# Normalising the fp16 query and key parts by the largest query and key weights, with a measured softmax scale

A Trainium2 kernel in raw Bass, reviewed for correctness before it was run.

## The reference

~~~python
import numpy as np
import jax
import jax.numpy as jnp
def _softmax(x, axis=-1):
    return jax.nn.softmax(x, axis=axis)
def _gelu(x):
    return jax.nn.gelu(x, approximate=True)
def _silu(x):
    return jax.nn.silu(x)
def _sigmoid(x):
    return jax.nn.sigmoid(x)
def _layernorm(x, axis=-1, eps=1e-05):
    m = jnp.mean(x, axis=axis, keepdims=True)
    v = jnp.var(x, axis=axis, keepdims=True)
    return (x - m) / jnp.sqrt(v + eps)
def _scatter_add(tgt, idx, src, axis=0):
    return tgt.at[idx].add(src)
def _segment_sum(src, seg, n):
    return jax.ops.segment_sum(src, seg, n)
kernel_name = 'mk_macaron_d1_jaxref_r8_9536fc'
def setup_inputs(seed: int=0):
    np.random.seed(seed)
    _w = jnp.asarray
    def _L0_attn_setup():
        import jax, jax.numpy as jnp
        import numpy as np
        B, T, D, S = (8, 512, 256, 128)
        def _layernorm(x, gamma, beta, eps=1e-05):
            mu = jnp.mean(x, axis=-1, keepdims=True)
            var = jnp.var(x, axis=-1, keepdims=True)
            return (x - mu) * jax.lax.rsqrt(var + eps) * gamma + beta
        key = jax.random.key(seed)
        ks = jax.random.split(key, 9)
        sd = 0.02
        return {'x': jax.random.normal(ks[0], (B, T, D), dtype=jnp.float32), 'gamma': jnp.ones((D,), dtype=jnp.float32), 'beta': jnp.zeros((D,), dtype=jnp.float32), 'W_in': jax.random.normal(ks[1], (D, 3 * S), dtype=jnp.float32) * sd, 'b_in': jnp.zeros((3 * S,), dtype=jnp.float32), 'W_out': jax.random.normal(ks[2], (S, D), dtype=jnp.float32) * sd, 'b_out': jnp.zeros((D,), dtype=jnp.float32), 'W_skip': jax.random.normal(ks[3], (D, D), dtype=jnp.float32) * sd, 'b_skip': jnp.zeros((D,), dtype=jnp.float32)}
    _L0_attn_in = _L0_attn_setup()
    def _L0_ffn_setup():
        import jax, jax.numpy as jnp
        import numpy as np
        import math
        N_EMBD = 256
        N_HEAD = 16
        HEAD_DIM = N_EMBD // N_HEAD
        B, T = (2, 256)
        key = jax.random.key(seed)
        k1, k2, k3 = jax.random.split(key, 3)
        x = jax.random.normal(k1, (B, T, N_EMBD), dtype=jnp.float32)
        W_gate = jax.random.normal(k2, (N_HEAD, N_EMBD), dtype=jnp.float32) * 0.02
        W_qkv = jax.random.normal(k3, (3 * N_EMBD, N_EMBD), dtype=jnp.float32) * 0.02
        return {'x': x, 'W_gate': W_gate, 'W_qkv': W_qkv}
    _L0_ffn_in = _L0_ffn_setup()
    _d = {'L0_attn_x': _L0_attn_in['x'], 'L0_attn_gamma': _L0_attn_in['gamma'], 'L0_attn_beta': _L0_attn_in['beta'], 'L0_attn_W_in': _L0_attn_in['W_in'], 'L0_attn_b_in': _L0_attn_in['b_in'], 'L0_attn_W_out': _L0_attn_in['W_out'], 'L0_attn_b_out': _L0_attn_in['b_out'], 'L0_attn_W_skip': _L0_attn_in['W_skip'], 'L0_attn_b_skip': _L0_attn_in['b_skip'], 'L0_ffn_W_gate': _L0_ffn_in['W_gate'], 'L0_ffn_W_qkv': _L0_ffn_in['W_qkv']}
    _x0 = _d['L0_attn_x']
    _d['L0_attn_x'] = jax.random.normal(jax.random.fold_in(jax.random.key(seed), 1), (1, 2048, 256), dtype=_x0.dtype)
    del _x0
    return _d
def reference(L0_attn_x, L0_attn_gamma, L0_attn_beta, L0_attn_W_in, L0_attn_b_in, L0_attn_W_out, L0_attn_b_out, L0_attn_W_skip, L0_attn_b_skip, L0_ffn_W_gate, L0_ffn_W_qkv):
    def _L0_attn_ref(x, gamma, beta, W_in, b_in, W_out, b_out, W_skip, b_skip):
        import jax, jax.numpy as jnp
        import numpy as np
        B, T, D, S = (8, 512, 256, 128)
        def _layernorm(x, gamma, beta, eps=1e-05):
            mu = jnp.mean(x, axis=-1, keepdims=True)
            var = jnp.var(x, axis=-1, keepdims=True)
            return (x - mu) * jax.lax.rsqrt(var + eps) * gamma + beta
        u = _layernorm(x, gamma, beta)
        gates = jnp.einsum('btd,de->bte', u, W_in) + b_in
        S_ = W_out.shape[0]
        delta, b_proj, c_proj = (gates[..., :S_], gates[..., S_:2 * S_], gates[..., 2 * S_:])
        alpha = jax.nn.sigmoid(delta)
        tc = jnp.tanh(c_proj)
        def step(h, inp):
            a_t, b_t, tc_t = inp
            h = (1.0 - a_t) * h + a_t * b_t
            return (h, h * tc_t)
        h0 = jnp.zeros((x.shape[0], S_), dtype=x.dtype)
        _, y = jax.lax.scan(step, h0, (alpha.transpose(1, 0, 2), b_proj.transpose(1, 0, 2), tc.transpose(1, 0, 2)))
        y = y.transpose(1, 0, 2)
        out = jnp.einsum('bts,sd->btd', y, W_out) + b_out
        out = out + jnp.einsum('btd,de->bte', x, W_skip) + b_skip
        return out
    def _L0_ffn_ref(x, W_gate, W_qkv):
        import jax, jax.numpy as jnp
        import numpy as np
        import math
        N_EMBD = 256
        N_HEAD = 16
        HEAD_DIM = N_EMBD // N_HEAD
        B, T = (2, 256)
        Bb, Tt, C = x.shape
        H, hd = (N_HEAD, HEAD_DIM)
        gating = jax.nn.softmax(x @ W_gate.T, axis=-1)
        idx = jnp.argmax(gating, axis=-1)
        indicator = jax.nn.one_hot(idx, H, dtype=gating.dtype)
        top1_val = jnp.max(gating, axis=-1, keepdims=True)
        gating_top1 = indicator * top1_val
        qkv = x @ W_qkv.T
        q, k, v = jnp.split(qkv, 3, axis=-1)
        k = k.reshape(Bb, Tt, H, hd)
        v = v.reshape(Bb, Tt, H, hd)
        k_shared = jnp.einsum('bth,bthd->btd', indicator, k)
        v_shared = jnp.einsum('bth,bthd->btd', gating_top1, v)
        q = q.reshape(Bb, Tt, H, hd).transpose(0, 2, 1, 3)
        att = jnp.einsum('bhqd,bkd->bhqk', q, k_shared) * (1.0 / math.sqrt(hd))
        causal = jnp.tril(jnp.ones((Tt, Tt), dtype=bool))
        att = jnp.where(causal[None, None, :, :], att, -jnp.inf)
        att = jax.nn.softmax(att, axis=-1)
        y = jnp.einsum('bhqk,bkd->bhqd', att, v_shared)
        y = y.transpose(0, 2, 1, 3).reshape(Bb, Tt, C)
        return y
    x = L0_attn_x
    x = x + 0.5 * _L0_ffn_ref(_layernorm(x, axis=-1), L0_ffn_W_gate, L0_ffn_W_qkv)
    x = x + _L0_attn_ref(_layernorm(x, axis=-1), L0_attn_gamma, L0_attn_beta, L0_attn_W_in, L0_attn_b_in, L0_attn_W_out, L0_attn_b_out, L0_attn_W_skip, L0_attn_b_skip)
    x = x + 0.5 * _L0_ffn_ref(_layernorm(x, axis=-1), L0_ffn_W_gate, L0_ffn_W_qkv)
    return x
_drawn_inputs = setup_inputs
def setup_inputs(seed=0):
    import zlib
    import numpy as np
    out = dict(_drawn_inputs(seed))
    spreads = {'L0_attn_gamma': (1.0, 0.6),
     'L0_attn_beta': (0.0, 0.8),
     'L0_attn_b_in': (0.0, 0.8),
     'L0_attn_b_out': (0.0, 0.1),
     'L0_attn_b_skip': (0.0, 0.1)}
    factors = {'L0_attn_W_in': 3.771,
     'L0_attn_W_out': 3.696,
     'L0_ffn_W_gate': 4.967,
     'L0_ffn_W_qkv': 4.142}
    for name, (base, spread) in spreads.items():
        noise = np.random.default_rng([zlib.crc32(name.encode()), seed]).standard_normal(out[name].shape)
        drawn = base * np.exp(spread * noise) if base else spread * noise
        out[name] = jnp.asarray(drawn.astype(out[name].dtype))
    for name, factor in factors.items():
        out[name] = (out[name] * factor).astype(out[name].dtype)
    return out
~~~

## The kernel before

This version passed the check below.

Parts that the change does not touch are left out, as marked.

~~~python
import concourse.bass as bass
from concourse import mybir
from contextlib import ExitStack
T = 2048
D = 256
H = 16
HD = D // H
S = 128
P = 128
EPS = 1e-5
NT = T // P
QW = 512
NCH = T // QW
TC = QW // P
GH = 4
NG = H // GH
DC = D // P
VW = 32
RING = 3
NB = 4
LAG = 3
DIAG_BUFS = 4
WARM_UP = 5
SCALE = 1.0 / HD ** 0.5
LOWEST = -3e38
HALF = P // 2
Q_PART = (0, 0, 1)
K_PART = (0, 1, 0)
KX = HD * len(Q_PART)
M_SCALE = 256.0
ROWS_X = [slice(HALF * par, HALF * par + KX) for par in range(2)]
ROWS_M = [slice(HALF * par + KX, HALF * par + KX + 2) for par in range(2)]
ROWS_XM = [slice(HALF * par, HALF * par + KX + 2) for par in range(2)]
# ... lines 34 to 37 left out
UNITS = [(0, c, g) for c in range(NCH) for g in range(NG)] \
    + [(1, c, g) for c in (1, 2, 3, 0) for g in range(NG)]
STEPS = [(u, j) for u, (_, c, _) in enumerate(UNITS) for j in range(key_tiles(c))]
FIRST = [next(s for s, (v, _) in enumerate(STEPS) if v == u) for u in range(len(UNITS))]
LAST = [max(s for s, (v, _) in enumerate(STEPS) if v == u) for u in range(len(UNITS))]
# ... lines 43 to 62 left out
BANKS = [max_banks(c) for c in range(NCH)]
def on_diagonal(e):
    return e[0] == "max" and BANKS[UNITS[e[1]][1]][e[2]][0] == "diag"
def prepare(l, c):
    return [("stats", l, c), ("norm", l, c), ("turn", l, c, 0), ("turn", l, c, 1), ("gate", l, c), ("pick", l, c),
            ("q", l, c, 0), ("kv", l, c, 0), ("choose", l, c, 0), ("qout", l, c, 0), ("q", l, c, 1),
            ("kv", l, c, 1), ("choose", l, c, 1), ("qin", l, c, 0), ("qout", l, c, 1),
            ("kv", l, c, 2), ("choose", l, c, 2), ("kv", l, c, 3), ("choose", l, c, 3), ("qin", l, c, 1),
            ("kpack", l, c), ("keys", l, c)]
def branch(c):
    return [("stats", 2, c), ("norm", 2, c), ("turn", 2, c, 0), ("turn", 2, c, 1), ("gates", c, 0), ("gates", c, 2),
            ("gates", c, 1), ("scan", c), ("skip", c, 0), ("skip", c, 1), ("rec", c, 0), ("rec", c, 1), ("add", c)]
FIRST_WORK = [("weights", r) for r in range(6)] + [("wgate",)] + prepare(0, 0)
SIDE_WORK = [(-9, 9, prepare(0, 1)), (9, 9, [("bias",)]), (9, 27, prepare(0, 2)), (39, 47, prepare(0, 3)),
             (47, 68, branch(0)), (68, 80, prepare(1, 0)), (99, 124, branch(1)), (124, 132, prepare(1, 1)),
             (132, 138, branch(2)), (138, 155, prepare(1, 2)), (189, 199, branch(3)), (201, 201, prepare(1, 3))]
SIDE = [(a + (b - a) * n / len(work), e) for a, b, work in SIDE_WORK for n, e in enumerate(work)]
SIDE_KINDS = {e[0] for e in FIRST_WORK} | {e[0] for _, e in SIDE}
RINGED = {"weights", "wgate", "bias", "turn", "gate", "kv", "q", "keys", "gates", "skip", "rec", "fin", "row", "max"}
WEIGHT = {
    "weights": (300, [("ACT", 400)]), "wgate": (150, [("ACT", 200)]), "bias": (400, [("DVE", 200)]),
    "stats": (0, [("DVE", 2200), ("POOL", 1500)]), "norm": (0, [("ACT", 2300)]), "turn": (800, [("ACT", 600)]),
    "gate": (2800, [("DVE", 500), ("ACT", 250)]), "pick": (0, [("DVE", 1500)]),
    "kv": (1900, [("DVE", 690)]), "choose": (0, [("DVE", 1020)]), "q": (1900, [("ACT", 600), ("DVE", 690)]),
    "qout": (0, []), "qin": (0, []), "kpack": (0, [("ACT", 700), ("POOL", 350)]), "keys": (350, [("ACT", 600)]), "gates": (1900, [("ACT", 690)]), "scan": (0, [("DVE", 1300), ("POOL", 1300)]),
    "skip": (1900, [("ACT", 950)]), "rec": (1000, [("DVE", 700)]), "add": (0, [("POOL", 2400)]),
    "oev": (0, [("ACT", 600)]), "fin": (800, [("DVE", 750), ("POOL", 750)]), "out": (0, []),
    "join": (0, [("DVE", 700)]), "fold": (0, [("DVE", 1150)]), "row": (250, [("ACT", 260)]),
}
HANDOFF, TURN_MODE, ROW_TRIP, QUERY_TRIP, MASK = 60, 110, 2500, 8000, 1100
SAME_MODE, MAXIMA_FIRST = 300, 2000
def width(s):
    u, j = STEPS[s]
    return QW - P * key_tile(UNITS[u][1], j)[1]
def weights(e, past):
    if e[0] == "qk":
        return 0.437 * width(e[1]), "rows", [("ACT", 200 + 1.504 * width(e[1]))]
# ... lines 100 to 211 left out
ORDER = weave()
NO, RING_NO, KIND_COUNT = {}, {}, {}
# ... lines 214 to 226 left out
RING_USERS = [_e for _e in ORDER if _e[0] in RINGED]
DIAGONAL = [j < TC for _, j in STEPS]
DIAGONAL_BEFORE = [sum(DIAGONAL[:s]) for s in range(len(STEPS))]
DIAG_BANKS = [_e for _e in ORDER if on_diagonal(_e)]
DIAG_NO = {_e: _n for _n, _e in enumerate(DIAG_BANKS)}
TURNS = [_e for _e in ORDER if _e[0] == "turn" and _e[3] == DC - 1]
def filled(e):
    return RING_NO[e] + 1
def prep_no(l, c):
# ... lines 236 to 238 left out
def macaron_block(nc, x, gamma, beta, w_in, b_in, w_out, b_out, w_skip, b_skip, w_gate, w_qkv, out):
    f32, f16 = mybir.dt.float32, mybir.dt.float16
    ALU, ACT, AX = mybir.AluOpType, mybir.ActivationFunctionType, mybir.AxisListType.X
    q_scratch = nc.dram_tensor("q_scratch", (2 * NCH, 2, DC, P, QW), f16, kind="Internal").ap()
    ctx = ExitStack()
    with ctx:
        def sb(name, shape, dt=f32):
            return ctx.enter_context(nc.sbuf_tensor(name, shape, dt))
        def pb(name, shape, dt=f32):
            return ctx.enter_context(nc.psum_tensor(name, shape, dt))
        def sem(name):
            return ctx.enter_context(nc.semaphore(name))
# ... lines 251 to 258 left out
        gamma_c = sb("gamma_c", [P, DC])
        beta_c = sb("beta_c", [P, DC])
        b_in_c = sb("b_in_c", [P, 3])
        b_gate = sb("b_gate", [P, 3])
        b_half = sb("b_half", [P, 1])
        b_out_r = sb("b_out_r", [P, D])
        b_skip_r = sb("b_skip_r", [P, D])
        b_sum = b_out_r
        ident = sb("ident", [P, P])
        ident_h = sb("ident_h", [P, P], f16)
        half = sb("half", [P, 2 * TC])
        rank = sb("rank", [P, TC, H])
        stats = sb("stats", [P, TC, 6])
        mv = sb("mv", [P, TC, 2])
        var = sb("var", [P, TC])
        var2 = sb("var2", [P, TC])
        r1 = sb("r1", [P, TC])
        r2 = sb("r2", [P, TC])
        rstd = sb("rstd", [P, TC])
        shift = sb("shift", [P, TC])
        s1 = sb("s1", [P, TC])
        u = sb("u", [P, TC, D])
        ut = sb("ut", [P, DC, QW])
        u2t = sb("u2t", [P, DC, QW])
        gmx = sb("gmx", [P, TC])
# ... lines 284 to 316 left out
        ps_o = pb("ps_o", [P, QW])
        def bank_of(e):
            return ps_x[RING_NO[e] % RING]
        def as_rows(bank):
# ... lines 321 to 333 left out
        s_qk = sem("s_qk")
        s_exp = sem("s_exp")
        s_msk = sem("s_msk")
        s_pv = sem("s_pv")
        s_oe = sem("s_oe")
        s_xa = sem("s_xa")
        s_rc = sem("s_rc")
        s_c1 = sem("s_c1")
        s_c2 = sem("s_c2")
        s_mx = sem("s_mx")
        s_dm = sem("s_dm")
        s_df = sem("s_df")
        s_ident = sem("s_ident")
        s_const = sem("s_const")
        s_var = sem("s_var")
        s_std = sem("s_std")
        s_ln = sem("s_ln")
        s_ge = sem("s_ge")
        s_q1 = sem("s_q1")
        s_kv = sem("s_kv")
        s_k1 = sem("s_k1")
        s_krow = sem("s_krow")
        s_bias = sem("s_bias")
        s_xb = sem("s_xb")
        s_kp = sem("s_kp")
# ... lines 359 to 377 left out
        def _(sp):
# ... lines 379 to 382 left out
            sp.dma_start(gamma_c[:, :], gamma.rearrange("(a p) -> p a", p=P),
                         allow_slow_non_contiguous=True).then_inc(s_wcol, 16)
            sp.dma_start(beta_c[:, :], beta.rearrange("(a p) -> p a", p=P),
                         allow_slow_non_contiguous=True).then_inc(s_wcol, 16)
            sp.dma_start(b_in_c[:, :], b_in.rearrange("(a p) -> p a", p=P),
                         allow_slow_non_contiguous=True).then_inc(s_wcol, 16)
# ... lines 389 to 393 left out
            for e in ORDER:
                if e[0] == "qout":
                    _, l, c, b = e
                    n = prep_no(l, c)
                    sp.wait_ge(s_rd, FREED["q", l, c, b])
                    sp.dma_start(q_scratch[n, :, b].rearrange("a p t -> p a t"), q_part[:, :, b, :])\
                        .then_inc(s_qw[b], 16)
# ... lines 401 to 413 left out
                elif e[0] == "row":
                    l, c, g = UNITS[e[1]]
                    sp.wait_ge(s_ra, FREED[e])
                    if l:
                        sp.wait_ge(s_qk, scores_done(unit_no(0, c, g)))
# ... lines 419 to 425 left out
                    sp.wait_ge(s_xa, unit_no(1, c, NG - 1) + 1)
                    sp.dma_start(out[0, c * QW:(c + 1) * QW, :].rearrange("(t p) d -> p t d", p=P),
                                 bands(c)).then_inc(s_out, 16)
            sp.wait_ge(s_out, 16 * NCH)
        @block.gpsimd
        def _(pool):
            g_ = nc.gpsimd
            n_own = [0]
            def own(ins):
                n_own[0] += 1
                ins.then_inc(s_pch, 1)
                pool.wait_ge(s_pch, n_own[0])
            own(g_.memset(ident[:, :], 0.0))
            g_.affine_select(out=ident[:, :], in_=ident[:, :], compare_op=ALU.not_equal, fill=1.0,
                             base=0, pattern=[[-1, P]], channel_multiplier=1).then_inc(s_ident, 1)
            g_.memset(half[:, TC:2 * TC], 0.5)
            own(g_.memset(half[:, 0:TC], -0.5))
            def constants():
                for h in range(H):
                    g_.memset(rank[:, :, h:h + 1], float(H - h))
                pool.wait_ge(s_ident, 1)
                g_.tensor_copy(ident_h[:, :], ident[:, :])
                own(g_.memset(k_rows[:, :, :], 0.0))
                for par in range(2):
                    g_.memset(k_rows[:, :, ROWS_M[par]], -M_SCALE)
# ... lines 451 to 454 left out
            def stats_of(e):
                _, l, c = e
                k = NO[e]
                pool.wait_ge(s_var, k + 1)
                if k:
                    pool.wait_ge(s_ln, k)
                own(g_.tensor_scalar(var[:, :], mv[:, :, 1], EPS, None, ALU.add))
                if l == 2:
# ... lines 463 to 471 left out
                own(g_.tensor_tensor(shift[:, :], mv[:, :, 0], rstd[:, :], op=ALU.mult))
                g_.tensor_scalar(shift[:, :], shift[:, :], -1.0, None, ALU.mult).then_inc(s_std, 1)
            def attention(e):
                if e[0] == "qk":
                    _, s, hp = e
                    v, j = STEPS[s]
                    if j < TC:
                        pool.wait_ge(s_exp, 2 * s + hp + 1)
                        pr = probs[:, s % NB, 2 * hp:2 * hp + 2, P * j:P * j + P]
                        g_.affine_select(out=pr, in_=pr, compare_op=ALU.is_ge, fill=0.0, base=0,
                                         pattern=[[0, 2], [1, P]], channel_multiplier=-1).then_inc(s_msk, 1)
                elif e[0] == "fin":
                    l, c, g = UNITS[e[1]]
                    pool.wait_ge(s_rd, FREED[e])
                    xs = x_sb[:, TC * c:TC * c + TC, g * GH * HD:(g + 1) * GH * HD]
                    g_.tensor_tensor(xs, xs, y_att[:, :, :].rearrange("p (i h) d -> p i (h d)", h=GH),
                                     op=ALU.add).then_inc(s_xa, 1)
            def diagonal(e):
                n = DIAG_NO[e]
                if n % 2:
                    pool.wait_ge(s_ra, FREED[e])
                    d = diag_pair(n // 2)
                    g_.affine_select(out=d, in_=d, compare_op=ALU.is_ge, fill=LOWEST, base=0,
                                     pattern=[[0, 2 * GH], [-1, P]], channel_multiplier=1).then_inc(s_dm, 1)
            def keys_rest(e):
                n = prep_no(*e[1:])
                pool.wait_ge(s_k1, n + 1)
                parts = k_rows[:, :, :].rearrange("p t (g d) -> p t g d", d=HD)
                g_.tensor_tensor(parts[:, :, 1::4, :], kv[:, :, 0:HD].unsqueeze(2).to_broadcast([P, TC, 2, HD]),
                                 parts[:, :, 0::4, :], op=ALU.subtract).then_inc(s_krow, 1)
            def recurrence(e):
                kind = e[0]
                if kind == "bias":
                    pool.wait_ge(s_wcol, 48)
                    pool.wait_ge(s_wrow, 32)
                    g_.tensor_tensor(b_sum[:, :], b_out_r[:, :], b_skip_r[:, :], op=ALU.add)
                    pool.wait_ge(s_rd, FREED[e])
                    g_.tensor_scalar(b_half[:, :], b_gate[:, 0:1], 0.5, None, ALU.mult)
                    for dc in range(DC):
                        last = g_.tensor_scalar(w_in_sb[:, dc, :], w_in_sb[:, dc, :], gamma_c[:, dc:dc + 1],
                                                None, ALU.mult)
                    last.then_inc(s_bias, 1)
                    pool.wait_ge(s_bias, 1)
                elif kind == "norm":
                    c = e[2]
                    pool.wait_ge(s_ln, NO[e] + 1)
                    g_.tensor_tensor(bands(c), bands(c), b_sum[:, :].unsqueeze(1).to_broadcast([P, TC, D]),
                                     op=ALU.add).then_inc(s_xb, 1)
                elif kind == "gates":
                    c = e[1]
                    pool.wait_ge(s_ra, FREED[e])
                    if c:
                        pool.wait_ge(s_h, c)
                    g_.tensor_scalar(keep[:, :], th[:, :], -0.5, 0.5, ALU.mult, ALU.add)
                    g_.tensor_scalar(alpha[:, :], th[:, :], 0.5, 0.5, ALU.mult, ALU.add).then_inc(s_kp, 1)
                elif kind == "scan":
                    c = e[1]
                    pool.wait_ge(s_h, c + 1)
                    pool.wait_ge(s_ra, FREED["gates", c, 2])
                    g_.tensor_tensor(y_rec[:, :], hst[:, c % 2, :], tc_sb[:, :], op=ALU.mult).then_inc(s_yr, 1)
                elif kind == "add":
                    c = e[1]
                    pool.wait_ge(s_rd, FREED["rec", c, 1])
                    pool.wait_ge(s_ra, FREED["skip", c, 1])
                    g_.tensor_tensor(bands(c), bands(c), sk[:, :, :], op=ALU.add).then_inc(s_x2, 1)
            for e in ORDER:
# ... lines 538 to 551 left out
        def _(act):
# ... lines 553 to 555 left out
            def norm(e):
                k = NO[e]
                act.wait_ge(s_std, k + 1)
                if k:
                    act.wait_ge(s_fill, filled(TURNS[k - 1]))
                _, l, c = e
                for t in range(TC):
# ... lines 563 to 565 left out
            def evict(e):
                bank = bank_of(e)
                act.wait_ge(s_fill, filled(e))
                if e[0] == "weights":
                    r = e[1]
                    a_.activation(wqkv_t[:, :, r * P:(r + 1) * P],
                                  bank[:, 0:DC * P].rearrange("p (a h) -> p a h", a=DC), ACT.Copy).then_inc(s_ra, 1)
                elif e[0] == "wgate":
                    a_.activation(wg_t[:, :, :], bank[:, 0:DC * H].rearrange("p (a h) -> p a h", a=DC), ACT.Copy)\
                        .then_inc(s_ra, 1)
                elif e[0] == "turn":
                    dst = u2t if e[1] == 2 else ut
                    a_.activation(dst[:, e[3], :], bank[:, :], ACT.Copy).then_inc(s_ra, 1)
                elif e[0] == "keys":
                    _, l, c = e
                    a_.activation(k_tl[:, l, c, :], bank[:, 0:QW // 2].bitcast(f16), ACT.Copy).then_inc(s_ra, 1)
                elif e[0] == "row":
                    v = e[1]
                    if v >= 2:
                        act.wait_ge(s_md[v % 2], 32 * (v // 2))
                    a_.activation(m_row[:, v % 2, :], as_rows(bank), ACT.Copy).then_inc(s_ra, 1)
            def preparation(e):
                kind, l, c = e[0], e[1], e[2]
                n = prep_no(l, c)
                if kind == "gate":
                    act.wait_ge(s_rd, FREED[e])
                    a_.activation(ge[:, :, :], gd[:, :, :], ACT.Exp).then_inc(s_ge, 1)
                elif kind == "q":
                    b = e[3]
                    act.wait_ge(s_fill, filled(e))
                    if n:
                        act.wait_ge(s_qw[b], 16 * n)
                    a_.activation(q_part[:, 0, b, :], bank_of(e)[:, :], ACT.Copy).then_inc(s_q1, 1)
                elif kind == "kpack":
                    act.wait_ge(s_kv, n + 1)
                    if n == 0:
                        act.wait_ge(s_const, 1)
                    else:
                        act.wait_ge(s_fill, filled(RING_USERS[max(RING_NO[p] for p in RING_NO
                                                                  if p[0] == "keys" and NO[p] == n - 1)]))
                    a_.activation(v_l[:, l, TC * c:TC * c + TC, 0:HD], kv[:, :, HD:2 * HD], ACT.Copy)
                    parts = k_rows[:, :, :].rearrange("p t (g d) -> p t g d", d=HD)
                    a_.activation(parts[:, :, 0::2, :], kv[:, :, 0:HD].unsqueeze(2).to_broadcast([P, TC, 4, HD]),
                                  ACT.Copy).then_inc(s_k1, 1)
            def recurrence(e):
                kind, c, b = e
                bank = bank_of(e)
                act.wait_ge(s_fill, filled(e))
                if kind == "gates" and b == 0:
                    if c:
                        act.wait_ge(s_h, c)
                    else:
                        act.wait_ge(s_bias, 1)
                    a_.activation(th[:, :], bank[:, :], ACT.Tanh, bias=b_half[:, 0:1], scale=0.5).then_inc(s_ra, 1)
                elif kind == "gates" and b == 2:
                    if c:
                        act.wait_ge(s_fill, filled(("rec", c - 1, 1)))
                    a_.activation(tc_sb[:, :], bank[:, :], ACT.Tanh, bias=b_gate[:, 2:3]).then_inc(s_ra, 1)
                elif kind == "skip":
                    if c and b == 0:
                        act.wait_ge(s_x2, c)
                    for t in range(2):
                        last = a_.activation(sk[:, 2 * b + t, :], bank[:, t * D:(t + 1) * D], ACT.Copy,
                                             scale=s1[:, 2 * b + t:2 * b + t + 1])
                    last.then_inc(s_ra, 1)
            def attention(e):
                if e[0] == "max":
                    n = DIAG_NO[e]
                    act.wait_ge(s_fill, filled(e))
                    if n >= DIAG_BUFS:
                        act.wait_ge(s_df, (n - DIAG_BUFS) // 2 + 1)
                    a_.activation(d_sb[:, n % DIAG_BUFS, :], bank_of(e)[:, :], ACT.Copy).then_inc(s_ra, 1)
                elif e[0] == "qk":
                    _, s, hp = e
                    v, j = STEPS[s]
                    i = key_tile(UNITS[v][1], j)[1]
                    act.wait_ge(s_qk, 2 * s + hp + 1)
                    if hp == 0 and s >= NB:
                        act.wait_ge(s_pv, s - NB + 1)
                    a_.activation(probs[:, s % NB, 2 * hp:2 * hp + 2, P * i:QW],
                                  ps_s[hp][:, :, P * i:QW], ACT.Exp, scale=SCALE).then_inc(s_exp, 1)
                elif e[0] == "oev":
                    v = e[1]
                    act.wait_ge(s_pv, LAST[v] + 1)
                    if v:
                        act.wait_ge(s_fill, filled(("fin", v - 1)))
                    a_.activation(o_sb[:, :], ps_o[:, :], ACT.Copy).then_inc(s_oe, 1)
            for e in ORDER:
                if e[0] in ("qk", "oev") or on_diagonal(e):
                    attention(e)
                elif e[0] == "norm":
                    norm(e)
                elif e[0] in ("weights", "wgate", "turn", "keys", "row"):
# ... lines 659 to 664 left out
        def _(dve):
            v_ = nc.vector
            n_own = [0]
            def own(ins):
                n_own[0] += 1
                ins.then_inc(s_dch, 1)
# ... lines 671 to 676 left out
                elif l == 1:
                    dve.wait_ge(s_x2, c + 1)
                else:
                    dve.wait_ge(s_xa, unit_no(0, c, NG - 1) + 1)
                for t in range(TC):
                    last = v_.bn_stats(stats[:, t, :], x_sb[:, TC * c + t, :])
                own(last)
                if k:
                    dve.wait_ge(s_std, k)
                for t in range(TC):
                    last = v_.bn_aggr(mv[:, t, :], stats[:, t, :])
                last.then_inc(s_var, 1)
            def preparation(e):
                kind, l, c = e[0], e[1], e[2]
                n = prep_no(l, c)
                if kind == "gate":
                    dve.wait_ge(s_fill, filled(e))
                    gl = bank_of(e)[:, 0:TC * H].rearrange("p (t h) -> p t h", t=TC)
                    own(v_.tensor_reduce(gmx[:, :], gl, axis=AX, op=ALU.max))
                    if n:
                        dve.wait_ge(s_ge, n)
                    v_.tensor_tensor(gd[:, :, :], gl, gmx[:, :].unsqueeze(2).to_broadcast([P, TC, H]),
                                     op=ALU.subtract).then_inc(s_rd, 1)
                elif kind == "pick":
                    dve.wait_ge(s_rd, FREED["gate", l, c])
                    if n == 0:
                        dve.wait_ge(s_const, 1)
# ... lines 704 to 713 left out
                elif kind == "kv":
                    t = e[3]
                    dve.wait_ge(s_fill, filled(e))
                    w = pick[:, t, :, :].rearrange("p a h -> p (a h)")
                    v_.tensor_tensor(prod[:, :].rearrange("p (g d) -> p g d", d=HD),
                                     bank_of(e)[:, :].rearrange("p (g d) -> p g d", d=HD),
                                     w.unsqueeze(2).to_broadcast([P, 2 * H, HD]), op=ALU.mult)\
                        .then_inc(s_rd, 1)
                elif kind == "choose":
                    t = e[3]
                    dve.wait_ge(s_rd, FREED["kv", l, c, t])
                    if n and t == 0:
                        dve.wait_ge(s_krow, n)
                    last = v_.tensor_reduce(kv[:, t, :].rearrange("p (a d) -> p a d", a=2),
                                            prod[:, :].rearrange("p (a h d) -> p a d h", a=2, h=H),
                                            axis=AX, op=ALU.add)
                    if t < TC - 1:
                        own(last)
                    else:
                        last.then_inc(s_kv, 1)
                        dve.wait_ge(s_kv, n + 1)
                elif kind == "q":
                    b = e[3]
                    dve.wait_ge(s_q1, NO[e] + 1)
                    v_.tensor_tensor(q_part[:, 1, b, :], bank_of(e)[:, :], q_part[:, 0, b, :],
                                     op=ALU.subtract).then_inc(s_rd, 1)
            mx2_p = mx2[:, :].rearrange("p (o a x) -> p o a x", o=2, a=2)
            mxf_p = mxf[:, :].rearrange("p (o x) -> p o x", o=2)
            def maxima(e):
                v = e[1]
                if e[0] == "max":
                    _, slot, heads, tiles, w, _ = BANKS[UNITS[v][1]][e[2]]
                    h0, h1 = heads[0] // 2, heads[-1] // 2 + 1
                    i_step = tiles[-1] - tiles[0] or 1
                    dve.wait_ge(s_fill, filled(e))
                    v_.tensor_reduce(mxp[:, heads[0] % 2, h0:h1, tiles[0]:tiles[-1] + 1:i_step, slot],
                                     bank_of(e)[:, :].rearrange("p (h i k) -> p h i k", i=len(tiles), k=w),
                                     axis=AX, op=ALU.max).then_inc(s_rd, 1)
                elif e[0] == "fold":
                    i2 = e[2]
# ... lines 754 to 757 left out
                else:
                    c = UNITS[v][1]
                    dve.wait_ge(s_rd, FREED["max", v, len(BANKS[c]) - 1])
                    dve.wait_ge(s_df, 2 * v + 2)
                    if v:
                        dve.wait_ge(s_fill, filled(("row", v - 1)))
                    slots = mxp[:, :, :, :, 0:c + 3].rearrange("p o h i s -> p o (h i) s")
                    v_.tensor_reduce(mxf_p, slots, axis=AX, op=ALU.max).then_inc(s_c1, 1)
                    dve.wait_ge(s_c1, v + 1)
                    v_.tensor_scalar(mx2_p[:, :, 0, :], mxf_p, 1.0 / M_SCALE, None, ALU.mult).then_inc(s_c2, 1)
                    dve.wait_ge(s_c2, v + 1)
                    v_.scalar_tensor_tensor(mx2_p[:, :, 1, :], mxf_p, 1.0 / M_SCALE, mx2_p[:, :, 0, :],
                                            ALU.mult, ALU.subtract).then_inc(s_mx, 1)
                    dve.wait_ge(s_mx, v + 1)
            def finish(e):
                v = e[1]
                o = bank_of(e)[:, :].rearrange("p (g x) -> p g x", x=VW)
                dve.wait_ge(s_fill, filled(e))
                v_.reciprocal(rec[:, :], o[:, :, HD]).then_inc(s_rc, 1)
                dve.wait_ge(s_rc, v + 1)
                if v:
                    dve.wait_ge(s_xa, v)
                v_.tensor_tensor(y_att[:, :, :], o[:, :, 0:HD],
                                 rec[:, :].unsqueeze(2).to_broadcast([P, GH * TC, HD]), op=ALU.mult)\
                    .then_inc(s_rd, 1)
            def recurrence(e):
                kind = e[0]
                if kind == "bias":
                    dve.wait_ge(s_wcol, 48)
                    dve.wait_ge(s_fill, filled(e))
                    v_.tensor_tensor(b_gate[:, :], bank_of(e)[:, 0:3], b_in_c[:, :], op=ALU.add).then_inc(s_rd, 1)
                elif kind == "gates":
                    c = e[1]
                    dve.wait_ge(s_fill, filled(e))
                    dve.wait_ge(s_kp, c + 1)
                    v_.scalar_tensor_tensor(inp[:, :], bank_of(e)[:, :], b_gate[:, 1:2], alpha[:, :],
                                            ALU.add, ALU.mult).then_inc(s_rd, 1)
                elif kind == "scan":
                    c = e[1]
                    dve.wait_ge(s_rd, FREED["gates", c, 1])
                    h0 = hst[:, (c - 1) % 2, QW - 1:QW] if c else 0.0
                    if c >= 2:
# ... lines 800 to 803 left out
                elif kind == "rec":
                    _, c, i = e
                    dve.wait_ge(s_fill, filled(e))
                    dve.wait_ge(s_xb, c + 1)
                    xs = x_sb[:, TC * c + 2 * i:TC * c + 2 * i + 2, :].rearrange("p t d -> p (t d)")
                    v_.tensor_tensor(xs, bank_of(e)[:, :], xs, op=ALU.add).then_inc(s_rd, 1)
            for e in ORDER:
                if e[0] in ("fold", "join") or (e[0] == "max" and not on_diagonal(e)):
                    maxima(e)
                elif e[0] == "fin":
                    finish(e)
                elif e[0] == "stats":
                    stats_of(e)
                elif e[0] in ("gate", "pick", "kv", "choose", "q"):
                    preparation(e)
                elif e[0] in ("bias", "scan", "rec") or (e[0] == "gates" and e[2] == 1):
                    recurrence(e)
        @block.tensor
        def _(pe):
            mm, tr = nc.tensor.matmul, nc.tensor.transpose
            pe.wait_ge(s_ident, 1)
            with pe.Fori(0, WARM_UP):
                for i in range(4):
                    mm(ps_s[1][:, 0, i * P:(i + 1) * P], ident[:, :], ident[:, :], start=True, stop=True)
            def bank_free(e):
                if RING_NO[e] >= RING:
                    past = RING_USERS[RING_NO[e] - RING]
                    pe.wait_ge(s_ra if read_by_scalar(past) else s_rd, FREED[past])
                return bank_of(e)
            def loading(e):
                if NO[e] == 0:
                    pe.wait_ge(s_wqkv, 32)
                bank = bank_free(e)
                for dc in range(DC):
                    if e[0] == "weights":
                        last = tr(bank[:, dc * P:(dc + 1) * P], wqkv_n[:, e[1], dc * P:(dc + 1) * P], ident[:, :])
                    else:
                        last = tr(bank[:, dc * H:(dc + 1) * H], wg_n[:, dc * P:(dc + 1) * P], ident[0:H, 0:H])
                last.then_inc(s_fill, 1)
            def turn(e):
                _, l, c, dc = e
                pe.wait_ge(s_ln, NO["norm", l, c] + 1)
                bank = bank_free(e)
                for t in range(TC):
                    last = tr(bank[:, t * P:(t + 1) * P], u[:, t, dc * P:(dc + 1) * P], ident[:, :])
                last.then_inc(s_fill, 1)
            def preparation(e):
                kind, l, c = e[0], e[1], e[2]
                bank = bank_free(e)
                if kind in ("gate", "kv", "q"):
                    pe.wait_ge(s_ra, max(FREED["turn", l, c, 1], FREED["wgate",]))
                if kind == "gate":
                    for t in range(TC):
# ... lines 857 to 869 left out
                else:
                    pe.wait_ge(s_krow, prep_no(l, c) + 1)
                    keys = bank[:, 0:QW // 2].bitcast(f16)
                    for t in range(TC):
                        last = tr(keys[:, t * P:(t + 1) * P], k_rows[:, t, :], ident_h[:, :])
                last.then_inc(s_fill, 1)
            def recurrence(e):
                kind = e[0]
                bank = bank_free(e)
                if kind == "bias":
                    pe.wait_ge(s_wbr, 48)
                    pe.wait_ge(s_wcol, 48)
                    for b in range(3):
                        for dc in range(DC):
# ... lines 884 to 923 left out
            def attention(e):
                if e[0] == "fin":
                    bank = bank_free(e)
                    pe.wait_ge(s_oe, e[1] + 1)
                    for i in range(TC):
                        last = tr(bank[:, i * P:(i + 1) * P], o_sb[:, i * P:(i + 1) * P], ident[:, :])
                    last.then_inc(s_fill, 1)
                    return
                s = e[1]
# ... lines 933 to 935 left out
                if e[0] == "qk":
                    hp = e[2]
                    if s:
                        pe.wait_ge(s_exp, 2 * (s - 1) + hp + 1)
                    if j == 0 and hp == 0:
                        pe.wait_ge(s_md[v % 2], 32 * (v // 2 + 1))
                    for hh in range(2):
                        last = mm(ps_s[hp][:, hh, P * i:QW], k_cols(ROWS_XM, hh, l, kt, P),
                                  q_rows(ROWS_XM, c, g, 2 * hp + hh, P * i, QW - P * i), start=True, stop=True)
                    last.then_inc(s_qk, 1)
                else:
                    pe.wait_ge(s_exp, 2 * s + 2)
                    if DIAGONAL[s]:
                        pe.wait_ge(s_msk, 2 * DIAGONAL_BEFORE[s] + 2)
                    if j == 0 and v:
                        pe.wait_ge(s_oe, v)
                    for hh in range(GH):
                        last = mm(ps_o[VW * hh:VW * hh + VW, P * i:QW], v_l[:, l, kt, :],
                                  probs[:, s % NB, hh, P * i:QW], start=j == 0, stop=j == key_tiles(c) - 1)
                    last.then_inc(s_pv, 1)
            for e in ORDER:
                if e[0] in ("max", "row"):
                    maxima(e)
                elif e[0] in ("qk", "pv", "fin"):
                    attention(e)
                elif e[0] in ("weights", "wgate"):
                    loading(e)
                elif e[0] == "turn":
                    turn(e)
                elif e[0] in ("gate", "kv", "q", "keys"):
                    preparation(e)
                elif e[0] in ("bias", "gates", "skip", "rec"):
                    recurrence(e)
_INS = ['L0_attn_x', 'L0_attn_gamma', 'L0_attn_beta', 'L0_attn_W_in', 'L0_attn_b_in', 'L0_attn_W_out',
        'L0_attn_b_out', 'L0_attn_W_skip', 'L0_attn_b_skip', 'L0_ffn_W_gate', 'L0_ffn_W_qkv']
_OUTS = [((1, T, D), 'float32')]
def kernel(**inputs):
    import numpy as _np
    import concourse.bacc as _bacc
    from concourse import mybir as _mybir
# ... lines 976 to 978 left out
    for name in _INS:
        a = _np.ascontiguousarray(inputs[name])
        arrays[f"in_{name}_dram"] = a
        args.append(nc.dram_tensor(f"in_{name}_dram", a.shape, _mybir.dt.from_np(a.dtype), kind="ExternalInput").ap())
    for i, (shape, dtype) in enumerate(_OUTS):
        dt = _mybir.dt.from_np(_np.dtype(dtype))
        args.append(nc.dram_tensor(f"out_{i}_dram", shape, dt, kind="ExternalOutput").ap())
# ... lines 986 to 990 left out
~~~

## The change

The kernel splits queries and keys into fp16 parts, so their size should not depend on the magnitude of `W_qkv`. The change takes the largest absolute weight of the query block and of the key block. It spreads both to all partitions with a small transpose and a ones-matmul, and divides queries and keys by them while they are split. The product of the two maxima times `SCALE` then becomes the per-partition scale of the attention `Exp`, so the softmax is unchanged mathematically.

~~~diff
--- before.py
+++ after.py
@@ -71,17 +71,18 @@
             ("kpack", l, c), ("keys", l, c)]
 def branch(c):
     return [("stats", 2, c), ("norm", 2, c), ("turn", 2, c, 0), ("turn", 2, c, 1), ("gates", c, 0), ("gates", c, 2),
             ("gates", c, 1), ("scan", c), ("skip", c, 0), ("skip", c, 1), ("rec", c, 0), ("rec", c, 1), ("add", c)]
-FIRST_WORK = [("weights", r) for r in range(6)] + [("wgate",)] + prepare(0, 0)
+FIRST_WORK = [("weights", r) for r in range(6)] + [("wgate",), ("range", 0), ("range", 1)] + prepare(0, 0)
 SIDE_WORK = [(-9, 9, prepare(0, 1)), (9, 9, [("bias",)]), (9, 27, prepare(0, 2)), (39, 47, prepare(0, 3)),
              (47, 68, branch(0)), (68, 80, prepare(1, 0)), (99, 124, branch(1)), (124, 132, prepare(1, 1)),
              (132, 138, branch(2)), (138, 155, prepare(1, 2)), (189, 199, branch(3)), (201, 201, prepare(1, 3))]
 SIDE = [(a + (b - a) * n / len(work), e) for a, b, work in SIDE_WORK for n, e in enumerate(work)]
 SIDE_KINDS = {e[0] for e in FIRST_WORK} | {e[0] for _, e in SIDE}
-RINGED = {"weights", "wgate", "bias", "turn", "gate", "kv", "q", "keys", "gates", "skip", "rec", "fin", "row", "max"}
+RINGED = {"weights", "wgate", "range", "bias", "turn", "gate", "kv", "q", "keys", "gates", "skip", "rec", "fin", "row", "max"}
 WEIGHT = {
-    "weights": (300, [("ACT", 400)]), "wgate": (150, [("ACT", 200)]), "bias": (400, [("DVE", 200)]),
+    "weights": (300, [("ACT", 400)]), "wgate": (150, [("ACT", 200)]), "range": (100, [("DVE", 400)]),
+    "bias": (400, [("DVE", 200)]),
     "stats": (0, [("DVE", 2200), ("POOL", 1500)]), "norm": (0, [("ACT", 2300)]), "turn": (800, [("ACT", 600)]),
     "gate": (2800, [("DVE", 500), ("ACT", 250)]), "pick": (0, [("DVE", 1500)]),
     "kv": (1900, [("DVE", 690)]), "choose": (0, [("DVE", 1020)]), "q": (1900, [("ACT", 600), ("DVE", 690)]),
     "qout": (0, []), "qin": (0, []), "kpack": (0, [("ACT", 700), ("POOL", 350)]), "keys": (350, [("ACT", 600)]), "gates": (1900, [("ACT", 690)]), "scan": (0, [("DVE", 1300), ("POOL", 1300)]),
@@ -267,8 +268,16 @@
         ident = sb("ident", [P, P])
         ident_h = sb("ident_h", [P, P], f16)
         half = sb("half", [P, 2 * TC])
         rank = sb("rank", [P, TC, H])
+        w_abs = sb("w_abs", [P, 2])
+        w_top = sb("w_top", [2, 1])
+        w_diag = sb("w_diag", [2, 2])
+        ones = sb("ones", [2, P])
+        w_max = sb("w_max", [P, 2])
+        w_inv = sb("w_inv", [P, 2])
+        e_scale = sb("e_scale", [P, 1])
+        k_in = sb("k_in", [P, TC, HD])
         stats = sb("stats", [P, TC, 6])
         mv = sb("mv", [P, TC, 2])
         var = sb("var", [P, TC])
         var2 = sb("var2", [P, TC])
@@ -342,8 +351,9 @@
         s_c2 = sem("s_c2")
         s_mx = sem("s_mx")
         s_dm = sem("s_dm")
         s_df = sem("s_df")
+        s_abs = sem("s_abs")
         s_ident = sem("s_ident")
         s_const = sem("s_const")
         s_var = sem("s_var")
         s_std = sem("s_std")
@@ -434,8 +444,9 @@
             def own(ins):
                 n_own[0] += 1
                 ins.then_inc(s_pch, 1)
                 pool.wait_ge(s_pch, n_own[0])
+            g_.memset(ones[:, :], 1.0)
             own(g_.memset(ident[:, :], 0.0))
             g_.affine_select(out=ident[:, :], in_=ident[:, :], compare_op=ALU.not_equal, fill=1.0,
                              base=0, pattern=[[-1, P]], channel_multiplier=1).then_inc(s_ident, 1)
             g_.memset(half[:, TC:2 * TC], 0.5)
@@ -496,9 +507,12 @@
             def keys_rest(e):
                 n = prep_no(*e[1:])
                 pool.wait_ge(s_k1, n + 1)
                 parts = k_rows[:, :, :].rearrange("p t (g d) -> p t g d", d=HD)
-                g_.tensor_tensor(parts[:, :, 1::4, :], kv[:, :, 0:HD].unsqueeze(2).to_broadcast([P, TC, 2, HD]),
+                if n == 0:
+                    pool.wait_ge(s_rd, FREED["range", 1])
+                own(g_.tensor_scalar(k_in[:, :, :], kv[:, :, 0:HD], w_inv[:, 1:2], None, ALU.mult))
+                g_.tensor_tensor(parts[:, :, 1::4, :], k_in[:, :, :].unsqueeze(2).to_broadcast([P, TC, 2, HD]),
                                  parts[:, :, 0::4, :], op=ALU.subtract).then_inc(s_krow, 1)
             def recurrence(e):
                 kind = e[0]
                 if kind == "bias":
@@ -594,9 +608,12 @@
                     b = e[3]
                     act.wait_ge(s_fill, filled(e))
                     if n:
                         act.wait_ge(s_qw[b], 16 * n)
-                    a_.activation(q_part[:, 0, b, :], bank_of(e)[:, :], ACT.Copy).then_inc(s_q1, 1)
+                    else:
+                        act.wait_ge(s_rd, FREED["range", 1])
+                    a_.activation(q_part[:, 0, b, :], bank_of(e)[:, :], ACT.Copy, scale=w_inv[:, 0:1])\
+                        .then_inc(s_q1, 1)
                 elif kind == "kpack":
                     act.wait_ge(s_kv, n + 1)
                     if n == 0:
                         act.wait_ge(s_const, 1)
@@ -605,9 +622,9 @@
                                                                   if p[0] == "keys" and NO[p] == n - 1)]))
                     a_.activation(v_l[:, l, TC * c:TC * c + TC, 0:HD], kv[:, :, HD:2 * HD], ACT.Copy)
                     parts = k_rows[:, :, :].rearrange("p t (g d) -> p t g d", d=HD)
                     a_.activation(parts[:, :, 0::2, :], kv[:, :, 0:HD].unsqueeze(2).to_broadcast([P, TC, 4, HD]),
-                                  ACT.Copy).then_inc(s_k1, 1)
+                                  ACT.Copy, scale=w_inv[:, 1:2]).then_inc(s_k1, 1)
             def recurrence(e):
                 kind, c, b = e
                 bank = bank_of(e)
                 act.wait_ge(s_fill, filled(e))
@@ -642,9 +659,9 @@
                     act.wait_ge(s_qk, 2 * s + hp + 1)
                     if hp == 0 and s >= NB:
                         act.wait_ge(s_pv, s - NB + 1)
                     a_.activation(probs[:, s % NB, 2 * hp:2 * hp + 2, P * i:QW],
-                                  ps_s[hp][:, :, P * i:QW], ACT.Exp, scale=SCALE).then_inc(s_exp, 1)
+                                  ps_s[hp][:, :, P * i:QW], ACT.Exp, scale=e_scale[:, 0:1]).then_inc(s_exp, 1)
                 elif e[0] == "oev":
                     v = e[1]
                     act.wait_ge(s_pv, LAST[v] + 1)
                     if v:
@@ -685,8 +702,21 @@
                     dve.wait_ge(s_std, k)
                 for t in range(TC):
                     last = v_.bn_aggr(mv[:, t, :], stats[:, t, :])
                 last.then_inc(s_var, 1)
+            def ranges(e):
+                bank = bank_of(e)
+                dve.wait_ge(s_fill, filled(e))
+                if e[1] == 0:
+                    own(v_.tensor_reduce(w_top[:, :], bank[0:2, 0:P], axis=AX, op=ALU.max))
+                    own(v_.tensor_scalar(w_top[:, :], w_top[:, :], 1e-30, None, ALU.max))
+                    v_.tensor_scalar(w_diag[:, :], ident[0:2, 0:2], w_top[:, 0:1], None, ALU.mult)\
+                        .then_inc(s_rd, 1)
+                else:
+                    own(v_.tensor_copy(w_max[:, :], bank[:, 0:2]))
+                    own(v_.reciprocal(w_inv[:, :], w_max[:, :]))
+                    v_.scalar_tensor_tensor(e_scale[:, :], w_max[:, 0:1], SCALE, w_max[:, 1:2],
+                                            ALU.mult, ALU.mult).then_inc(s_rd, 1)
             def preparation(e):
                 kind, l, c = e[0], e[1], e[2]
                 n = prep_no(l, c)
                 if kind == "gate":
@@ -734,10 +764,10 @@
                         dve.wait_ge(s_kv, n + 1)
                 elif kind == "q":
                     b = e[3]
                     dve.wait_ge(s_q1, NO[e] + 1)
-                    v_.tensor_tensor(q_part[:, 1, b, :], bank_of(e)[:, :], q_part[:, 0, b, :],
-                                     op=ALU.subtract).then_inc(s_rd, 1)
+                    v_.scalar_tensor_tensor(q_part[:, 1, b, :], bank_of(e)[:, :], w_inv[:, 0:1], q_part[:, 0, b, :],
+                                            ALU.mult, ALU.subtract).then_inc(s_rd, 1)
             mx2_p = mx2[:, :].rearrange("p (o a x) -> p o a x", o=2, a=2)
             mxf_p = mxf[:, :].rearrange("p (o x) -> p o x", o=2)
             def maxima(e):
                 v = e[1]
@@ -813,8 +843,14 @@
                 elif e[0] == "fin":
                     finish(e)
                 elif e[0] == "stats":
                     stats_of(e)
+                    if NO[e] == 0:
+                        dve.wait_ge(s_wqkv, 32)
+                        v_.tensor_reduce(w_abs[:, :], wqkv_n[:, 0:2 * DC, :].rearrange("p (a r) d -> p a (r d)", a=2),
+                                         axis=AX, op=ALU.max, apply_absolute_value=True).then_inc(s_abs, 1)
+                elif e[0] == "range":
+                    ranges(e)
                 elif e[0] in ("gate", "pick", "kv", "choose", "q"):
                     preparation(e)
                 elif e[0] in ("bias", "scan", "rec") or (e[0] == "gates" and e[2] == 1):
                     recurrence(e)
@@ -839,8 +875,16 @@
                         last = tr(bank[:, dc * P:(dc + 1) * P], wqkv_n[:, e[1], dc * P:(dc + 1) * P], ident[:, :])
                     else:
                         last = tr(bank[:, dc * H:(dc + 1) * H], wg_n[:, dc * P:(dc + 1) * P], ident[0:H, 0:H])
                 last.then_inc(s_fill, 1)
+            def ranges(e):
+                bank = bank_free(e)
+                if e[1] == 0:
+                    pe.wait_ge(s_abs, 1)
+                    tr(bank[0:2, 0:P], w_abs[:, :], ident[:, :]).then_inc(s_fill, 1)
+                else:
+                    pe.wait_ge(s_rd, FREED["range", 0])
+                    mm(bank[:, 0:2], ones[:, :], w_diag[:, :], start=True, stop=True).then_inc(s_fill, 1)
             def turn(e):
                 _, l, c, dc = e
                 pe.wait_ge(s_ln, NO["norm", l, c] + 1)
                 bank = bank_free(e)
@@ -959,8 +1003,10 @@
                 elif e[0] in ("qk", "pv", "fin"):
                     attention(e)
                 elif e[0] in ("weights", "wgate"):
                     loading(e)
+                elif e[0] == "range":
+                    ranges(e)
                 elif e[0] == "turn":
                     turn(e)
                 elif e[0] in ("gate", "kv", "q", "keys"):
                     preparation(e)
~~~

## The check

The check is the build for the chip, then a run in the instruction-level simulator with its race detector on. The run must end, and the outputs must be finite and agree with the reference within bounds. The ways it can end:

A. it passes
B. a data race: two accesses to the same memory (SBUF, PSUM or DRAM) that nothing orders, a PSUM bank conflict among them
C. a semaphore race: a wait that different increments can meet, or an increment or clear that is not ordered with a wait and can change what the wait sees
D. deadlock or hang: instructions wait on each other for ever, whether the build finds the cycle, the simulator stops, or the run times out
E. NaN or inf turns up in an output or on the way
F. wrong values: finite, but they differ from the reference by more than the check allows
G. a read of memory that was never written or still holds another tile's data, or an access out of bounds
H. the build refuses the kernel: no space, an operand or instruction that the hardware rules do not allow, or a check of the builder such as low-precision accumulation
I. the chip stops the program with an error

## The review, before the run

**Least trusted place: order of the new events on VectorE.** All engines walk the one list `ORDER`. The change sets `FIRST_WORK` to six `weights`, then `("wgate",), ("range", 0), ("range", 1)`, then `prepare(0, 0)`, whose first entry is `("stats", 0, 0)`.

VectorE has no branch for `weights` or `wgate`, so in list order its first event is `("range", 0)`. There `ranges` starts with `dve.wait_ge(s_fill, filled(e))`. Six `weights` and one `wgate` come before it in the ring, so `RING_NO` is 7 and the wait is for 8.

TensorE raises `s_fill` to 7 with those loads. It then reaches its own `("range", 0)` and executes `pe.wait_ge(s_abs, 1)` before the transpose that would make the eighth increment.

The only increment of `s_abs` is on VectorE, in the dispatch branch `elif e[0] == "stats"`, after `stats_of(e)` and under `if NO[e] == 0`. No stats event precedes `range` in `FIRST_WORK`. `prepare(0, 1)` sits in the side list from position -9, and `prepare(0, 0)` comes after both range events.

VectorE therefore waits for TensorE's eighth fill, and TensorE waits for a reduction that VectorE issues only after that wait. ScalarE then blocks in `norm` on `s_std`, and GpSimd blocks on `s_var`. Nothing else increments `s_abs` or `s_fill`.

Only a `weave()` that hoists stats ahead of the range events would escape. Its body is not shown. The hand-chosen order inside `prepare` suggests that each work list keeps its order. Before the change the position of stats was harmless, because no earlier entry concerned VectorE.

**Other suspicions, checked separately:**
- Ring: `range` is in `RINGED`, and both range banks are read by VectorE, which increments `s_rd` once per event. This is right if the unseen `read_by_scalar` lists the ScalarE kinds, so that `range` falls to `s_rd`.
- `ones`: its memset has no increment of its own, but later GpSimd instructions lead to `s_ident`, which TensorE awaits. The memsets of `half` use the same pattern.
- `ident` read by VectorE: it follows `s_fill` from TensorE, which already waited on `s_ident`.
- `w_top`, `w_max`, `w_inv`: each read after write on VectorE goes through `own`. `w_diag` reaches TensorE through `FREED["range", 0]`.
- `w_inv`, `e_scale` on ScalarE: the first `q` waits on `FREED["range", 1]`. The later `kpack` and `Exp` follow in program order. GpSimd has its own wait at `n == 0`.
- `k_in`: GpSimd is the sole writer and reader. The write is owned, and reuse follows `s_krow`, then TensorE's key transpose, then the next `kpack` and `s_k1`.
- `kv`: the GpSimd read finishes before `s_krow`, which VectorE awaits before refilling it.
- Shapes: `wqkv_n[:, 0:2 * DC, :]` covers blocks 0–3, that is 256 query and 256 key rows, and reduces to `[P, 2]`. The transpose gives `[2, P]`. Ones `[2, P]` against a 2×2 diagonal gives `[P, 2]`.
- Operands: one PSUM input per VectorE instruction, and SBUF inputs start at partition 0. A pointer scale on `ACT.Copy` already exists in `skip`. `apply_absolute_value` is the one new argument name.
- Space: the new tensors add under 1 KiB per partition, against roughly 208 KiB usable by the Trainium skill's SBUF page.
- Numerics: the weight deviation is about 0.083 with a maximum near 0.37. Query deviation of about 1.3 becomes about 3.6, comfortable in fp16. Maxima and scores are scaled alike, and `e_scale` restores the factor. The fp16 remainder uses the same scaled value. The 1e-30 floor prevents division by zero.

No data race or wrong formula stands out. The circular wait at the start is the fault unless hidden scheduling undoes it.

Chances: A 17%, B 3%, C 1%, D 72%, E 1%, F 2%, G 1%, H 3%, I 0%.

Forecast: D

## The result

The version deadlocked.

~~~text
DeadlockException: Deadlock detected!
simulate(): machine quiescent with 38 timeline(s) still parked — deadlock:
  core 0 I-1465: parked on SemWait { wait: SyncWait { sync_type: semaphore, id: 148, ant_name: Some("s_std"), wait_mode: sem_ge_imm, wait_value: Some(1), wait_reg: None }, receive_overhead_ns: 8 }
  core 0 I-1466: parked on DeviceAcquire { device: Engine { engine: Activation, component: WAIT_STAGE }, role: OTHER, parts: DeviceParts { mask: 65535, mode: 0 } }
  core 0 I-1467: parked on DeviceAcquire { device: Engine { engine: Activation, component: WAIT_STAGE }, role: OTHER, parts: DeviceParts { mask: 65535, mode: 0 } }
  core 0 I-1468: parked on DeviceAcquire { device: Engine { engine: Activation, component: WAIT_STAGE }, role: OTHER, parts: DeviceParts { mask: 65535, mode: 0 } }
  core 0 I-1470: parked on DeviceAcquire { device: Engine { engine: Activation, component: WAIT_STAGE }, role: OTHER, parts: DeviceParts { mask: 65535, mode: 0 } }
  core 0 I-1472: parked on DeviceAcquire { device: Engine { engine: Activation, component: WAIT_STAGE }, role: OTHER, parts: DeviceParts { mask: 65535, mode: 0 } }
  core 0 I-1474: parked on DeviceAcquire { device: Engine { engine: Activation, component: WAIT_STAGE }, role: OTHER, parts: DeviceParts { mask: 65535, mode: 0 } }
  core 0 I-1476: parked on DeviceAcquire { device: Engine { engine: Activation, component: WAIT_STAGE }, role: OTHER, parts: DeviceParts { mask: 65535, mode: 0 } }
  core 0 I-349: parked on SemWait { wait: SyncWait { sync_type: semaphore, id: 147, ant_name: Some("s_var"), wait_mode: sem_ge_imm, wait_value: Some(1), wait_reg: None }, receive_overhead_ns: 35 }
  core 0 I-351: parked on DeviceAcquire { device: Engine { engine: Pool, component: WAIT_STAGE }, role: OTHER, parts: DeviceParts { mask: 65535, mode: 0 } }
  core 0 I-353: parked on DeviceAcquire { device: Engine { engine: Pool, component: WAIT_STAGE }, role: OTHER, parts: DeviceParts { mask: 65535, mode: 0 } }
  core 0 I-355: parked on DeviceAcquire { device: Engine { engine: Pool, component: WAIT_STAGE }, role: OTHER, parts: DeviceParts { mask: 65535, mode: 0 } }
  core 0 I-356: parked on DeviceAcquire { device: Engine { engine: Pool, component: WAIT_STAGE }, role: OTHER, parts: DeviceParts { mask: 65535, mode: 0 } }
  core 0 I-357: parked on DeviceAcquire { device: Engine { engine: Pool, component: WAIT_STAGE }, role: OTHER, parts: DeviceParts { mask: 65535, mode: 0 } }
  core 0 I-358: parked on DeviceAcquire { device: Engine { engine: Pool, component: WAIT_STAGE }, role: OTHER, parts: DeviceParts { mask: 65535, mode: 0 } }
[cut]
~~~

## The repair

A later version passed the same check. Against the failing version:

~~~diff
--- before.py
+++ after.py
@@ -66,19 +66,20 @@
 def prepare(l, c):
     return [("stats", l, c), ("norm", l, c), ("turn", l, c, 0), ("turn", l, c, 1), ("gate", l, c), ("pick", l, c),
             ("q", l, c, 0), ("kv", l, c, 0), ("choose", l, c, 0), ("qout", l, c, 0), ("q", l, c, 1),
             ("kv", l, c, 1), ("choose", l, c, 1), ("qin", l, c, 0), ("qout", l, c, 1),
             ("kv", l, c, 2), ("choose", l, c, 2), ("kv", l, c, 3), ("choose", l, c, 3), ("qin", l, c, 1),
             ("kpack", l, c), ("keys", l, c)]
 def branch(c):
     return [("stats", 2, c), ("norm", 2, c), ("turn", 2, c, 0), ("turn", 2, c, 1), ("gates", c, 0), ("gates", c, 2),
             ("gates", c, 1), ("scan", c), ("skip", c, 0), ("skip", c, 1), ("rec", c, 0), ("rec", c, 1), ("add", c)]
-FIRST_WORK = [("weights", r) for r in range(6)] + [("wgate",), ("range", 0), ("range", 1)] + prepare(0, 0)
+FIRST_WORK = [("weights", r) for r in range(6)] + [("wgate",)] + prepare(0, 0)
+FIRST_WORK[8:8] = [("range", 0), ("range", 1)]
 SIDE_WORK = [(-9, 9, prepare(0, 1)), (9, 9, [("bias",)]), (9, 27, prepare(0, 2)), (39, 47, prepare(0, 3)),
              (47, 68, branch(0)), (68, 80, prepare(1, 0)), (99, 124, branch(1)), (124, 132, prepare(1, 1)),
              (132, 138, branch(2)), (138, 155, prepare(1, 2)), (189, 199, branch(3)), (201, 201, prepare(1, 3))]
 SIDE = [(a + (b - a) * n / len(work), e) for a, b, work in SIDE_WORK for n, e in enumerate(work)]
 SIDE_KINDS = {e[0] for e in FIRST_WORK} | {e[0] for _, e in SIDE}
 RINGED = {"weights", "wgate", "range", "bias", "turn", "gate", "kv", "q", "keys", "gates", "skip", "rec", "fin", "row", "max"}
 WEIGHT = {
     "weights": (300, [("ACT", 400)]), "wgate": (150, [("ACT", 200)]), "range": (100, [("DVE", 400)]),
     "bias": (400, [("DVE", 200)]),
~~~

## Why

**Waiter and holder in code order.** The cycle is between VectorE and TensorE, and both follow `ORDER`.

The failing list is `FIRST_WORK = [("weights", r) for r in range(6)] + [("wgate",), ("range", 0), ("range", 1)] + prepare(0, 0)`. The first entry of `prepare(0, 0)` is `("stats", 0, 0)`.

- VectorE does nothing for `weights` or `wgate`. It meets `("range", 0)` first, and `ranges` opens with `dve.wait_ge(s_fill, filled(e))`. Later in its program comes the stats branch, which ends with `.then_inc(s_abs, 1)` under `if NO[e] == 0:`.
- TensorE runs six `weights` and one `wgate`, which bring `s_fill` to 7. At `("range", 0)` it executes `pe.wait_ge(s_abs, 1)`. Only the next line, `tr(bank[0:2, 0:P], w_abs[:, :], ident[:, :]).then_inc(s_fill, 1)`, would bring the count to 8.

`RING_NO` of that event is 7, so VectorE waits for 8. TensorE waits for a reduction that lies behind VectorE's wait, and VectorE waits for the fill that lies behind TensorE's wait. Neither can move.

**How the message follows.** With stats never run on VectorE, `s_var` stays 0. GpSimd is parked on `s_var` with value 1, which is `pool.wait_ge(s_var, k + 1)` at k = 0. `s_std` therefore stays 0 too, and ScalarE is parked on it with value 1, at `act.wait_ge(s_std, k + 1)` in `norm`. Both lines are victims.

The `s_var` line also shows that VectorE did not complete `stats_of` for the first stats event. `stats_of` raises `s_var` before the new `dve.wait_ge(s_wqkv, 32)`, so VectorE stopped earlier than that wait.

**The repair.** It restores the plain list and adds `FIRST_WORK[8:8] = [("range", 0), ("range", 1)]`. Entries 0–5 are `weights`, 6 is `wgate`, 7 is `("stats", 0, 0)` and 8 is `norm`. The range events now stand between stats and norm.

VectorE issues the reduction and `s_abs` first and waits for fill 8 afterwards, so TensorE's wait can be met. `stats` is not in `RINGED`, so the range events keep ring numbers 7 and 8. In the shown code the first norm waits on `s_std`, which follows `s_var`, and these no longer wait on range.

This cures the cycle. It removes no wait and no check. The two lines are the whole diff, so the scaling arithmetic, the new buffers and every semaphore stand as they were, and they passed.

**Not settled.** The log is cut before any TensorE or VectorE line. Their two parked waits are derived from the code. The body of `weave()` is left out, so the order is inferred from the lists, the parked `s_var` wait and the repair.

## On a chip

By the code it would hang on a chip too: two engines' instruction streams each wait for a semaphore value that, in the shown code, only later instructions of the other would reach. The Trainium skill's page on debugging hangs lists an unsatisfiable set of semaphore waits as a cause of kernel hangs, ending in an execute timeout. No chip run is shown.

## The review in hindsight

The review was right and found the cycle the evidence supports. The deciding step was to write down each engine's own first events instead of reading the shared list as one program: "VectorE has no branch for `weights` or `wgate`, so in list order its first event is `("range", 0)`." It then found the sole `s_abs` increment in the later stats branch. The count of 7 against 8 on `s_fill` closed the loop, and its prediction that ScalarE would block on `s_std` and GpSimd on `s_var` matches the log.

It named the hidden `weave()` as the only escape and kept 17% for a pass, which was fair with the body left out.

One sentence is loose: "Nothing else increments `s_abs` or `s_fill`." Many TensorE events increment `s_fill`. What matters is that, in the shown code, the remaining increments stand behind TensorE's parked wait.

## What to carry to other kernels

When several engines walk one shared event list, a new event that needs a value hung on another event's handler, and on whose outcome the producing engine itself waits, must come after that event in the producing engine's list. Write out each engine's own subsequence around the insertion and check that every increment stands before any wait that indirectly depends on it. In a deadlock report, separate the victims from the cycle: here the visible parked waits on `s_std` and `s_var` were downstream of the two engines that blocked each other.
